# Layer-0 mixing moved into the next batch's iteration, top-k cut into four steps, and the stage plan of the loop redrawn

A Trainium2 kernel in raw Bass, reviewed for correctness before it was run.

## The reference

~~~python
import numpy as np
import jax
import jax.numpy as jnp
def _softmax(x, axis=-1):
    return jax.nn.softmax(x, axis=axis)
def _gelu(x):
    return jax.nn.gelu(x, approximate=True)
def _silu(x):
    return jax.nn.silu(x)
def _sigmoid(x):
    return jax.nn.sigmoid(x)
def _layernorm(x, axis=-1, eps=1e-05):
    m = jnp.mean(x, axis=axis, keepdims=True)
    v = jnp.var(x, axis=axis, keepdims=True)
    return (x - m) / jnp.sqrt(v + eps)
def _scatter_add(tgt, idx, src, axis=0):
    return tgt.at[idx].add(src)
def _segment_sum(src, seg, n):
    return jax.ops.segment_sum(src, seg, n)
kernel_name = 'mk_recurrent_d2_jaxref_r8_5a5467'
def setup_inputs(seed: int=0):
    np.random.seed(seed)
    _w = jnp.asarray
    def _L0_attn_setup():
        import jax, jax.numpy as jnp
        import numpy as np
        D_MODEL = 256
        NUM_HEADS = 32
        NUM_KV_GROUPS = 8
        D_K = D_MODEL // NUM_HEADS
        KV_DIM = D_K * NUM_KV_GROUPS
        B, S = (2, 256)
        key = jax.random.key(seed)
        ks = jax.random.split(key, 9)
        sd = 1.0 / np.sqrt(D_MODEL).astype(np.float32)
        return {'x': jax.random.normal(ks[0], (B, S, D_MODEL), jnp.float32), 'wq': jax.random.normal(ks[1], (D_MODEL, D_MODEL), jnp.float32) * sd, 'bq': jnp.zeros((D_MODEL,), jnp.float32), 'wk': jax.random.normal(ks[2], (D_MODEL, KV_DIM), jnp.float32) * sd, 'bk': jnp.zeros((KV_DIM,), jnp.float32), 'wv': jax.random.normal(ks[3], (D_MODEL, KV_DIM), jnp.float32) * sd, 'bv': jnp.zeros((KV_DIM,), jnp.float32), 'wo': jax.random.normal(ks[4], (D_MODEL, D_MODEL), jnp.float32) * sd, 'bo': jnp.zeros((D_MODEL,), jnp.float32)}
    _L0_attn_in = _L0_attn_setup()
    def _L0_ffn_setup():
        import jax, jax.numpy as jnp
        import numpy as np
        from jax import lax
        D_MODEL = 256
        D_CROSS = 1024
        D_RETR = 128
        D_PRIV = 128
        N_EXPERTS = 2048
        N_HEADS = 8
        K_PER_HEAD = 8
        NUM_KEYS = int(np.sqrt(N_EXPERTS))
        BATCH, SEQ = (2, 256)
        key = jax.random.key(seed)
        ks = jax.random.split(key, 10)
        s = 0.02
        return {'hidden_states': jax.random.normal(ks[0], (BATCH, SEQ, D_MODEL), jnp.float32), 'W_up': jax.random.normal(ks[1], (D_CROSS, D_MODEL), jnp.float32) * s, 'b_up': jnp.zeros((D_CROSS,), jnp.float32), 'W_down': jax.random.normal(ks[2], (D_PRIV, D_CROSS), jnp.float32) * s, 'b_down': jnp.zeros((D_PRIV,), jnp.float32), 'W_q': jax.random.normal(ks[3], (D_RETR * N_HEADS, D_PRIV), jnp.float32) * s, 'keys': jax.random.normal(ks[4], (N_HEADS, NUM_KEYS, 2, D_RETR // 2), jnp.float32) * s, 'down_embed': jax.random.normal(ks[5], (N_EXPERTS, D_PRIV), jnp.float32) * s, 'up_embed': jax.random.normal(ks[6], (N_EXPERTS, D_MODEL), jnp.float32) * s}
    _L0_ffn_in = _L0_ffn_setup()
    def _L1_attn_setup():
        import jax, jax.numpy as jnp
        import numpy as np
        B, T, C = (2, 256, 256)
        H, KVH = (16, 4)
        HD = C // H
        REP = H // KVH
        def _alibi_slopes(n_head):
            start = 2.0 ** (-2.0 ** (-(np.log2(n_head) - 3.0)))
            return jnp.asarray([start ** (i + 1) for i in range(n_head)], jnp.float32)
        key = jax.random.key(seed)
        ks = jax.random.split(key, 4)
        sc = 0.02
        return {'x': jax.random.normal(ks[0], (B, T, C), jnp.float32), 'Wq': jax.random.normal(ks[1], (C, C), jnp.float32) * sc, 'Wkv': jax.random.normal(ks[2], (C, HD * KVH * 2), jnp.float32) * sc, 'Wo': jax.random.normal(ks[3], (C, C), jnp.float32) * sc, 'bo': jnp.zeros((C,), jnp.float32)}
    _L1_attn_in = _L1_attn_setup()
    def _L1_ffn_setup():
        import jax, jax.numpy as jnp
        import numpy as np
        EPS = 1e-07
        def per_token_quant_int8(x, eps=EPS):
            absmax = jnp.max(jnp.abs(x), axis=-1, keepdims=True)
            scale = jnp.maximum(absmax, eps) / 127.0
            q = jnp.clip(jnp.round(x / scale), -128, 127).astype(jnp.int8)
            return (q, scale)
        key = jax.random.key(seed)
        k1, k2, k3, k4 = jax.random.split(key, 4)
        B, S, IN, OUT = (4, 512, 256, 256)
        x = jax.random.normal(k1, (B, S, IN), dtype=jnp.float32)
        weight = jax.random.randint(k2, (OUT, IN), -127, 128, dtype=jnp.int32).astype(jnp.int8)
        w_scale = jax.random.uniform(k3, (OUT, 1), dtype=jnp.float32) * 0.01 + 0.0001
        bias = jax.random.normal(k4, (OUT,), dtype=jnp.float32)
        return {'x': x, 'weight': weight, 'w_scale': w_scale, 'bias': bias}
    _L1_ffn_in = _L1_ffn_setup()
    _d = {'L0_attn_x': _L0_attn_in['x'], 'L0_attn_wq': _L0_attn_in['wq'], 'L0_attn_bq': _L0_attn_in['bq'], 'L0_attn_wk': _L0_attn_in['wk'], 'L0_attn_bk': _L0_attn_in['bk'], 'L0_attn_wv': _L0_attn_in['wv'], 'L0_attn_bv': _L0_attn_in['bv'], 'L0_attn_wo': _L0_attn_in['wo'], 'L0_attn_bo': _L0_attn_in['bo'], 'L0_ffn_W_up': _L0_ffn_in['W_up'], 'L0_ffn_b_up': _L0_ffn_in['b_up'], 'L0_ffn_W_down': _L0_ffn_in['W_down'], 'L0_ffn_b_down': _L0_ffn_in['b_down'], 'L0_ffn_W_q': _L0_ffn_in['W_q'], 'L0_ffn_keys': _L0_ffn_in['keys'], 'L0_ffn_down_embed': _L0_ffn_in['down_embed'], 'L0_ffn_up_embed': _L0_ffn_in['up_embed'], 'L1_attn_Wq': _L1_attn_in['Wq'], 'L1_attn_Wkv': _L1_attn_in['Wkv'], 'L1_attn_Wo': _L1_attn_in['Wo'], 'L1_attn_bo': _L1_attn_in['bo'], 'L1_ffn_weight': _L1_ffn_in['weight'], 'L1_ffn_w_scale': _L1_ffn_in['w_scale'], 'L1_ffn_bias': _L1_ffn_in['bias']}
    _x0 = _d['L0_attn_x']
    _d['L0_attn_x'] = jax.random.normal(jax.random.fold_in(jax.random.key(seed), 1), (4, 256, 256), dtype=_x0.dtype)
    del _x0
    return _d
def reference(L0_attn_x, L0_attn_wq, L0_attn_bq, L0_attn_wk, L0_attn_bk, L0_attn_wv, L0_attn_bv, L0_attn_wo, L0_attn_bo, L0_ffn_W_up, L0_ffn_b_up, L0_ffn_W_down, L0_ffn_b_down, L0_ffn_W_q, L0_ffn_keys, L0_ffn_down_embed, L0_ffn_up_embed, L1_attn_Wq, L1_attn_Wkv, L1_attn_Wo, L1_attn_bo, L1_ffn_weight, L1_ffn_w_scale, L1_ffn_bias):
    def _L0_attn_ref(x, wq, bq, wk, bk, wv, bv, wo, bo):
        import jax, jax.numpy as jnp
        import numpy as np
        D_MODEL = 256
        NUM_HEADS = 32
        NUM_KV_GROUPS = 8
        D_K = D_MODEL // NUM_HEADS
        KV_DIM = D_K * NUM_KV_GROUPS
        B, S = (2, 256)
        b, s, _ = x.shape
        Q = (x @ wq + bq).reshape(b, s, NUM_HEADS, D_K).transpose(0, 2, 1, 3)
        K = (x @ wk + bk).reshape(b, s, NUM_KV_GROUPS, D_K).transpose(0, 2, 1, 3)
        V = (x @ wv + bv).reshape(b, s, NUM_KV_GROUPS, D_K).transpose(0, 2, 1, 3)
        kv_repeat = NUM_HEADS // NUM_KV_GROUPS
        K_rep = jnp.repeat(K, kv_repeat, axis=1)
        V_rep = jnp.repeat(V, kv_repeat, axis=1)
        scale = 1.0 / jnp.sqrt(jnp.asarray(D_K, x.dtype))
        attn_scores = jnp.einsum('bhqd,bhkd->bhqk', Q, K_rep) * scale
        attn_weights = jax.nn.softmax(attn_scores, axis=-1)
        context = jnp.einsum('bhqk,bhkd->bhqd', attn_weights, V_rep)
        context = context.transpose(0, 2, 1, 3).reshape(b, s, D_MODEL)
        return context @ wo + bo
    def _L0_ffn_ref(hidden_states, W_up, b_up, W_down, b_down, W_q, keys, down_embed, up_embed):
        import jax, jax.numpy as jnp
        import numpy as np
        from jax import lax
        D_MODEL = 256
        D_CROSS = 1024
        D_RETR = 128
        D_PRIV = 128
        N_EXPERTS = 2048
        N_HEADS = 8
        K_PER_HEAD = 8
        NUM_KEYS = int(np.sqrt(N_EXPERTS))
        BATCH, SEQ = (2, 256)
        b, t, _ = hidden_states.shape
        act = jax.nn.silu
        h = act(jnp.einsum('btd,cd->btc', hidden_states, W_up) + b_up)
        h = jnp.einsum('btc,pc->btp', h, W_down) + b_down
        q = jnp.einsum('btp,rp->btr', h, W_q)
        q = q.reshape(b, t, 2, N_HEADS, D_RETR // 2).transpose(2, 0, 1, 3, 4)
        sim = jnp.einsum('pbthn,hkpn->pbthk', q, keys)
        scores, idx = lax.top_k(sim, K_PER_HEAD)
        sx, sy = (scores[0], scores[1])
        ix, iy = (idx[0], idx[1])
        all_scores = (sx[..., :, None] + sy[..., None, :]).reshape(b, t, N_HEADS, K_PER_HEAD * K_PER_HEAD)
        all_indices = (ix[..., :, None] * NUM_KEYS + iy[..., None, :]).reshape(b, t, N_HEADS, K_PER_HEAD * K_PER_HEAD)
        sc, pk = lax.top_k(all_scores, K_PER_HEAD)
        indices = jnp.take_along_axis(all_indices, pk, axis=-1)
        de = down_embed[indices]
        ue = up_embed[indices]
        z = jnp.einsum('btd,bthkd->bthk', h, de)
        z = act(z * jax.nn.softmax(sc, axis=-1))
        out = jnp.einsum('bthk,bthkd->btd', z, ue)
        return out
    def _L1_attn_ref(x, Wq, Wkv, Wo, bo):
        import jax, jax.numpy as jnp
        import numpy as np
        B, T, C = (2, 256, 256)
        H, KVH = (16, 4)
        HD = C // H
        REP = H // KVH
        def _alibi_slopes(n_head):
            start = 2.0 ** (-2.0 ** (-(np.log2(n_head) - 3.0)))
            return jnp.asarray([start ** (i + 1) for i in range(n_head)], jnp.float32)
        Bv, Tv, Cv = x.shape
        q = (x @ Wq).reshape(Bv, Tv, H, HD).transpose(0, 2, 1, 3)
        k, v = jnp.split(x @ Wkv, 2, axis=-1)
        k = k.reshape(Bv, Tv, KVH, HD).transpose(0, 2, 1, 3)
        v = v.reshape(Bv, Tv, KVH, HD).transpose(0, 2, 1, 3)
        qg = q.reshape(Bv, REP, KVH, Tv, HD)
        scores = jnp.einsum('brgtd,bgsd->brgts', qg, k) / jnp.sqrt(jnp.float32(HD))
        idx = jnp.arange(Tv)
        diff = (idx[None, :] - idx[:, None]).astype(jnp.float32)
        slopes = _alibi_slopes(H).reshape(REP, KVH)
        bias = jnp.tril(diff)[None, None] * slopes[:, :, None, None]
        causal = idx[None, :] <= idx[:, None]
        scores = jnp.where(causal[None, None, None], scores + bias[None], -jnp.inf)
        attn = jax.nn.softmax(scores, axis=-1)
        out = jnp.einsum('brgts,bgsd->brgtd', attn, v)
        out = out.reshape(Bv, H, Tv, HD).transpose(0, 2, 1, 3).reshape(Bv, Tv, Cv)
        return out @ Wo + bo
    def _L1_ffn_ref(x, weight, w_scale, bias):
        import jax, jax.numpy as jnp
        import numpy as np
        EPS = 1e-07
        def per_token_quant_int8(x, eps=EPS):
            absmax = jnp.max(jnp.abs(x), axis=-1, keepdims=True)
            scale = jnp.maximum(absmax, eps) / 127.0
            q = jnp.clip(jnp.round(x / scale), -128, 127).astype(jnp.int8)
            return (q, scale)
        q, in_scale = per_token_quant_int8(x)
        acc = jnp.einsum('bsk,nk->bsn', q, weight, preferred_element_type=jnp.int32)
        out = acc.astype(jnp.float32) * in_scale * w_scale[:, 0] + bias
        return out.astype(jnp.float16)
    x = L0_attn_x
    xn = _layernorm(x, axis=-1)
    s = _L0_attn_ref(xn, L0_attn_wq, L0_attn_bq, L0_attn_wk, L0_attn_bk, L0_attn_wv, L0_attn_bv, L0_attn_wo, L0_attn_bo)
    g = _silu(_L0_ffn_ref(xn, L0_ffn_W_up, L0_ffn_b_up, L0_ffn_W_down, L0_ffn_b_down, L0_ffn_W_q, L0_ffn_keys, L0_ffn_down_embed, L0_ffn_up_embed))
    x = x + s * g
    xn = _layernorm(x, axis=-1)
    s = _L1_attn_ref(xn, L1_attn_Wq, L1_attn_Wkv, L1_attn_Wo, L1_attn_bo)
    g = _silu(_L1_ffn_ref(xn, L1_ffn_weight, L1_ffn_w_scale, L1_ffn_bias))
    x = x + s * g
    return x
_drawn_inputs = setup_inputs
def setup_inputs(seed=0):
    import zlib
    import numpy as np
    out = dict(_drawn_inputs(seed))
    spreads = {'L0_attn_bq': (0.0, 0.8),
     'L0_attn_bk': (0.0, 2.0),
     'L0_attn_bv': (0.0, 0.8),
     'L0_attn_bo': (0.0, 2.0),
     'L0_ffn_b_up': (0.0, 0.8),
     'L0_ffn_b_down': (0.0, 0.8),
     'L1_attn_bo': (0.0, 0.8)}
    factors = {'L0_attn_wq': 8.0,
     'L0_attn_wk': 8.0,
     'L0_attn_wv': 8.0,
     'L0_attn_wo': 8.0,
     'L0_ffn_W_up': 8.0,
     'L0_ffn_W_down': 8.0,
     'L0_ffn_W_q': 8.0,
     'L0_ffn_keys': 8.0,
     'L0_ffn_down_embed': 8.0,
     'L0_ffn_up_embed': 8.0,
     'L1_attn_Wq': 39.96,
     'L1_attn_Wkv': 8.0,
     'L1_attn_Wo': 8.0,
     'L1_ffn_w_scale': 8.0,
     'L1_ffn_bias': 8.0}
    for name, (base, spread) in spreads.items():
        noise = np.random.default_rng([zlib.crc32(name.encode()), seed]).standard_normal(out[name].shape)
        drawn = base * np.exp(spread * noise) if base else spread * noise
        out[name] = jnp.asarray(drawn.astype(out[name].dtype))
    for name, factor in factors.items():
        out[name] = (out[name] * factor).astype(out[name].dtype)
    return out
~~~

## The kernel before

This version passed the check below.

Parts that the change does not touch are left out, as marked.

~~~python
import concourse.bass as bass
from concourse import mybir
from concourse.alu_op_type import AluOpType as ALU
from contextlib import ExitStack
F32 = mybir.dt.float32
BF16 = mybir.dt.bfloat16
F16 = mybir.dt.float16
I32 = mybir.dt.int32
U32 = mybir.dt.uint32
I8 = mybir.dt.int8
ACT = mybir.ActivationFunctionType
AX = mybir.AxisListType
P = 128
B, S, D = 4, 256, 256
TT = S // P
DC = D // P
H0, KV0, HD0 = 32, 8, 8
H1, KV1, HD1 = 16, 4, 16
VD = KV0 * HD0
PARTS = 3
PAIRS0 = [(a, c) for a in range(PARTS) for c in range(PARTS)]
PAIRS1 = PAIRS0[:-1]
SLOPE_ROWS = 2 * PARTS
CROSS, PRIV = 1024, 128
CB = CROSS // P
FH, TOP, NK, KD = 8, 8, 45, 64
NH = FH // 2
ROW = PRIV + D
GROUPS = TT * FH
ON_PE = 3
RING = 4
STEPS0 = H0 // 2
STEPS1 = H1 // 2
LN_EPS = 1e-5
Q_EPS = 1e-7
ROUND = 1.5 * 2.0 ** 23
RSQRT_SEED = float(0x5F3759DF)
NEWTON = 3
MASKED = -3.0e38
PLAN = [[("norm1", 0), ("norm0", 0)],
        [("qkv1", 0), ("up", 0), ("up", 1)],
        [("quant", 0), ("up", 2), ("up", 3), ("down", 0)],
        [("pair1", 0), ("pair1", 1), ("sim", 0)],
        [("pair1", 2), ("pair1", 3), ("top", 0)],
        [("pair1", 4), ("pair1", 5), ("sim", 1)],
        [("pair1", 6), ("pair1", 7), ("pair1", 8), ("pair1", 9)],
        [("fin1", 0), ("pair0", 0), ("pair0", 1)],
        [("pair0", 2), ("pair0", 3), ("top", 1)],
        [("pair0", 4), ("pair0", 5), ("keep", 0)],
        [("pair0", 6), ("pair0", 7)],
        [("pair0", 8), ("pair0", 9)],
        [("pair0", 10), ("pair0", 11), ("qkv0", 0)],
        [("pair0", 12), ("pair0", 13)],
        [("pair0", 14), ("pair0", 15)],
        [("pair0", 16), ("pair0", 17)]]
NEXT = {"norm0", "up", "down", "sim", "top", "keep", "qkv0"}
LAST = {"norm1", "qkv1", "quant", "pair1", "fin1"}
START = [("norm0", 0), ("up", 0), ("up", 1), ("up", 2), ("up", 3), ("down", 0), ("fold", 0), ("sim", 0), ("sim", 1),
         ("top", 0), ("keep", 0), ("top", 1), ("qkv0", 0)]
TAIL = [("norm1", 0), ("qkv1", 0), ("quant", 0)] + [("pair1", n) for n in range(H1 // 2 + 2)] + [("fin1", 0)]
USES = {"norm0": 1, "qkv0": 2, "up": CB // 2, "down": 1, "fold": 2, "sim": 2 * TT, "keep": 1,
        "norm1": 1, "qkv1": 2, "quant": 2, "fin1": 2, "mix0": 2}
LINKS = {"norm0": 16, "norm1": 16, "top": 16, "hand": 1, "split0": 3, "split1": 3, "group": TOP - ON_PE, "mix0": 5,
         "quant": 5, "o16": 1, "fin1": 4}
def in_turn(act_on, i, last, after):
    for s in range(GROUPS):
        act_on("group", i, s)
        for at, (stage, n) in enumerate(PLAN[s]):
            if at == 1:
                act_on("group_mid", i, s)
            if stage in NEXT:
                if after:
                    act_on(stage, i + 1, n)
            elif stage in LAST:
                if last:
                    act_on(stage, i - 1, n)
            else:
                act_on(stage, i, n)
        act_on("group_end", i, s)
    act_on("mix0", i, 0)
class Chain:
    def __init__(self, eng, sem, per_batch):
        self.eng, self.sem, self.per_batch = eng, sem, per_batch
    def begin(self, b):
        self.base, self.n = self.per_batch * b, 0
    def mark(self, ins):
        self.n += 1
        ins.then_inc(self.sem, 1)
    def settle(self, but=0):
        self.eng.wait_ge(self.sem, self.base + self.n - but)
    def hold(self, held):
        hold(self.eng, self.sem, self.base + self.n, held)
    def link(self, ins):
        self.mark(ins)
        self.settle()
    def end(self):
        assert self.n == self.per_batch, (self.n, self.per_batch)
def hold(eng, sem, value, held):
    eng.wait_ge(sem, value)
# ... lines 100 to 103 left out
def build(nc, x, consts, w, tab, out):
    ctx = ExitStack()
    with ctx:
        def sb(name, shape, dt=F32):
            return ctx.enter_context(nc.sbuf_tensor(name, shape, dt))
        def pb(name, shape, dt=F32):
            return ctx.enter_context(nc.psum_tensor(name, shape, dt))
        def sem(name):
            return ctx.enter_context(nc.semaphore(name))
# ... lines 113 to 193 left out
        scratch0 = nc.dram_tensor("scratch0", (PARTS, DC + 1, P, S), BF16, kind="Internal").ap()
        scratch1 = nc.dram_tensor("scratch1", (PARTS, DC + 1, P, S), BF16, kind="Internal").ap()
# ... lines 196 to 200 left out
        PT = sb("PT", [P, 2, 2, TT * S])
# ... lines 202 to 258 left out
        UPS_IN, SIMS_IN, ATT_IN, LATE_IN = (16 * len(tiles) for _, tiles in loads)
        STACK0_IN, STACK1_IN = 2 * 16 * len(PAIRS0), 2 * 16 * len(PAIRS1)
        HEADS, STEPS = (H0, H1), (STEPS0, STEPS1)
# ... lines 262 to 265 left out
        def _(sp):
# ... lines 267 to 277 left out
            for arrived, tiles in loads:
                for tile, src in tiles:
                    dst = tile if isinstance(tile, bass.AP) else full(tile)
                    sp.dma_start(dst, src).then_inc(arrived, 16)
            sp.wait_ge(split0_ready, 1)
            store_parts(scratch0, parts0, stored0)
            def iteration(i, last, after):
# ... lines 285 to 293 left out
                if last:
                    hold(sp, x1_ready, i, sp_held)
                sp.dma_start(full(xres), tokens(x, i)).then_inc(xres_in, 16)
                if last:
                    layer1(i - 1)
# ... lines 299 to 302 left out
            def layer1(b):
# ... lines 304 to 307 left out
                hold(sp, y_ready, b + 1, sp_held)
                sp.dma_start(tokens(out, b), full(gate)).then_inc(out_done, 16)
            iteration(0, False, True)
            with sp.Fori(1, B - 1) as i:
# ... lines 312 to 338 left out
        def _(pe):
# ... lines 340 to 342 left out
            def bank(stage, b, k):
# ... lines 344 to 348 left out
                return turn[n]
            def flip_tiles(ps, src, eye):
                for t in range(TT):
                    for c in range(DC):
                        ins = tr(ps[:, c * S + t * P:c * S + (t + 1) * P], src[:, t, c * P:(c + 1) * P], eye)
                return ins
            def nothing(b, _):
                pass
            def norm0(b, _):
                pe.wait_ge(xn0_ready, b + 1)
                flip_tiles(bank("norm0", b, 0), xn, full(ident)).then_inc(filled["norm0"], 1)
            def up(b, j):
                if j == 0:
                    pe.wait_ge(drained["norm0"], b + 1)
                ps = bank("up", b, j)
                for a in range(2):
                    for c in range(DC):
                        ins = mm(ps[:, a * S:(a + 1) * S], wup[:, c, (2 * j + a) * P:(2 * j + a + 1) * P], xnT[:, c, :],
                                 start=(c == 0), stop=(c == DC - 1))
                ins.then_inc(filled["up"], 1)
            def down(b, _):
                ps = bank("down", b, 0)
                for cb in range(CB):
                    if cb % 2 == 0:
                        pe.wait_ge(hs_ready, CB // 2 * b + cb // 2 + 1)
                    ins = mm(ps[:, 0:S], wdown[:, cb, :], hs[:, cb, :], start=(cb == 0), stop=(cb == CB - 1))
                ins.then_inc(filled["down"], 1)
            def fold(b, _):
                banks = [bank("fold", 0, 0), bank("fold", 0, 1)]
                for c in range(2 * NH):
                    for par in range(2):
                        r = slice(KD * par, KD * par + KD)
                        ins = mm(banks[par][:, c * NK:(c + 1) * NK], wqf[r, c, :], keys[r, c, :], start=True, stop=True)
                ins.then_inc(filled["fold"], 2)
                pe.wait_ge(drained["fold"], 2)
            def sim(b, t):
                if t == 0:
                    pe.wait_ge(drained["down"], b + 1)
                for par in range(2):
                    mm(bank("sim", b, 2 * t + par)[:, 0:2 * NH * NK], h2T[:, t * P:(t + 1) * P], simw[:, par, :],
                       start=True, stop=True).then_inc(filled["sim"], 1)
            def keep(b, _):
                ps = bank("keep", b, 0)
                for t in range(TT):
                    ins = tr(ps[:, t * P:(t + 1) * P], h2T[:, t * P:(t + 1) * P], full(ident))
                ins.then_inc(filled["keep"], 1)
            def qkv(stage, b, wq, wk, wv, srcT):
                ps = bank(stage, b, 0)
# ... lines 397 to 408 left out
                ins.then_inc(filled[stage], 1)
            def qkv0(b, _):
                qkv("qkv0", b, wq0, wk0, wv0, xnT)
            def norm1(b, _):
                pe.wait_ge(xn1_ready, b + 1)
                flip_tiles(bank("norm1", b, 0), xn1, full(ident)).then_inc(filled["norm1"], 1)
            def qkv1(b, _):
                pe.wait_ge(drained["norm1"], b + 1)
                qkv("qkv1", b, wq1, wk1, wv1, x1T)
            def quant(b, _):
                pe.wait_ge(qb_ready, b + 1)
                flip_tiles(bank("quant", b, 0)[:, 0:S].bitcast(BF16), qb, full(identb)).then_inc(filled["quant"], 1)
                pe.wait_ge(drained["quant"], 2 * b + 1)
                ps = bank("quant", b, 1)
                for t in range(TT):
                    for c in range(DC):
                        ins = mm(ps[:, t * D:(t + 1) * D], qbT[:, c, t * P:(t + 1) * P], w8b[:, c, :],
                                 start=(c == 0), stop=(c == DC - 1))
                ins.then_inc(filled["quant"], 1)
            def score(layer, b, m):
                if m >= 2:
# ... lines 430 to 467 left out
            def pair(layer, b, n):
# ... lines 469 to 473 left out
                if n >= 2:
                    values(layer, b, n - 2)
            def pair0(b, n):
                if n == 0:
                    pe.wait_ge(stack0_in, STACK0_IN * (b + 1))
                    pe.wait_ge(v0_ready, b + 1)
                pair(0, b, n)
            def pair1(b, n):
                if n == 0:
                    pe.wait_ge(stack1_in, STACK1_IN * (b + 1))
                    pe.wait_ge(drained["qkv1"], 2 * (b + 1))
                pair(1, b, n)
            def mix(layer, stage, b, wo):
                pe.wait_ge(heads_ready[layer], b + 1)
                flip_tiles(bank(stage, b, 0), heads, full(ident)).then_inc(filled[stage], 1)
                pe.wait_ge(drained[stage], 2 * b + 1)
                ps = bank(stage, b, 1)
                for t in range(TT):
# ... lines 492 to 494 left out
                ins.then_inc(filled[stage], 1)
            def fin1(b, _):
                mix(1, "fin1", b, wo1)
            def mix0(b, _):
                add_up(b, GROUPS - 1)
                mix(0, "mix0", b, wo0)
            def add_up(b, s):
                pe.wait_ge(diag_ready, GROUPS * b + s + 1)
                for k in range(ON_PE):
                    ins = mm(experts[:, s // FH, :], diag[:, s % 2, k, :], rows[:, s % RING, k, PRIV:ROW],
                             start=(s % FH == 0 and k == 0), stop=(s % FH == FH - 1 and k == ON_PE - 1))
                ins.then_inc(up_done, 1)
            def group_mid(b, s):
                if s >= 1:
                    add_up(b, s - 1)
            stages = {"norm0": norm0, "up": up, "down": down, "fold": fold, "sim": sim, "keep": keep, "top": nothing,
                      "qkv0": qkv0, "norm1": norm1, "qkv1": qkv1, "quant": quant, "pair0": pair0, "pair1": pair1, "fin1": fin1,
                      "mix0": mix0, "group": nothing, "group_mid": group_mid, "group_end": nothing}
            def act_on(stage, b, n):
                stages[stage](b, n)
            pe.sem_inc(up_done, RING)
            pe.wait_ge(ups_in, UPS_IN)
            for stage, n in START:
                if stage == "down":
                    pe.wait_ge(sims_in, SIMS_IN)
                if stage == "qkv0":
                    pe.wait_ge(att_in, ATT_IN)
                act_on(stage, 0, n)
            pe.wait_ge(late_in, LATE_IN)
            pe.wait_ge(halves, 2)
            pe.wait_ge(drained["qkv0"], 2)
            use[:] = 0, None, None
            in_turn(act_on, 0, False, True)
            with pe.Fori(1, B - 1) as i:
                pe.wait_ge(drained["mix0"], 2 * i)
                use[:] = 0, None, None
                in_turn(act_on, i, True, True)
            pe.wait_ge(drained["mix0"], 2 * (B - 1))
            use[:] = 0, None, None
            in_turn(act_on, B - 1, True, False)
            for stage, n in TAIL:
                act_on(stage, B - 1, n)
        @block.scalar
        def _(act):
            fn = nc.scalar.activation
            use = [0]
            def bank(stage, b, k):
                act.wait_ge(filled[stage], USES[stage] * b + k + 1)
                use[0] += 1
                return turn[(use[0] - 1) % 2]
            def copy_out(stage, b, k, dst, cols=512):
                fn(dst, bank(stage, b, k)[:, 0:cols], ACT.Copy).then_inc(drained[stage], 1)
            def norm0(b, _):
                copy_out("norm0", b, 0, xnT[:, :, :])
            def up(b, j):
                ps = bank("up", b, j)
                if j >= 2:
                    act.wait_ge(hs_ready, CB // 2 * b + j - 1)
                for a in range(2):
                    cb = 2 * j + a
                    fn(th_up[:, j % 2, a, :], ps[:, a * S:(a + 1) * S], ACT.Tanh, bias=bup_half[:, cb:cb + 1], scale=0.5)
                    ins = fn(u_up[:, j % 2, a, :], ps[:, a * S:(a + 1) * S], ACT.Identity, bias=bup[:, cb:cb + 1])
                ins.then_inc(drained["up"], 1)
            def down(b, _):
                fn(h2T[:, :], bank("down", b, 0)[:, 0:S], ACT.Identity, bias=bdown[:, 0:1], scale=0.5)\
                    .then_inc(drained["down"], 1)
            def fold(b, _):
                for par in range(2):
                    copy_out("fold", 0, par, simw[:, par, :], 2 * NH * NK)
            def sim(b, t):
                wait_from(act, topk_done, TT * b + t - 1)
                for par in range(2):
                    copy_out("sim", b, 2 * t + par, sims[:, t, par, :], 2 * NH * NK)
            def keep(b, _):
                wait_from(act, turned, b)
                copy_out("keep", b, 0, h2next[:, :, :], S)
            def topk(b, t):
                act.wait_ge(sdiff_ready, TT * b + t + 1)
                fn(full(sexp), full(sdiff), ACT.Exp).then_inc(sexp_ready, 1)
            def qkv0(b, _):
                ps = bank("qkv0", b, 0)
                for a in range(DC):
                    ins = fn(qk0[:, a, :], ps[:, a * S:(a + 1) * S], ACT.Identity, bias=bq0s[:, a:a + 1], scale=HD0 ** -0.5)
                ins.then_inc(drained["qkv0"], 1)
                ps = bank("qkv0", b, 1)
                fn(qk0[:, DC, :], ps[:, 0:S], ACT.Identity, bias=bk0[:, 0:1])
                fn(v0raw[:, :, :], ps[:, S:S + TT * VD], ACT.Copy).then_inc(drained["qkv0"], 1)
            def norm1(b, _):
                copy_out("norm1", b, 0, x1T[:, :, :])
            def qkv1(b, _):
                fn(qk1[:, 0:DC, :], bank("qkv1", b, 0)[:, :], ACT.Copy, scale=HD1 ** -0.5).then_inc(drained["qkv1"], 1)
                ps = bank("qkv1", b, 1)
                fn(qk1[:, DC, :], ps[:, 0:S], ACT.Copy)
                fn(v1[:, :, :], ps[:, S:S + TT * VD], ACT.Copy).then_inc(drained["qkv1"], 1)
            def quant(b, _):
                fn(qbT[:, :, :], bank("quant", b, 0)[:, 0:S].bitcast(BF16), ACT.Copy).then_inc(drained["quant"], 1)
                copy_out("quant", b, 1, qf[:, :, :])
                act.wait_ge(o16_ready, b + 1)
                fn(gate[:, :, :], o16[:, :, :], ACT.Tanh, scale=0.5).then_inc(gate1_ready, 1)
            def pair(layer, b, n):
                if n < STEPS[layer]:
# ... lines 596 to 605 left out
                if 1 <= n <= STEPS[layer]:
# ... lines 607 to 609 left out
                    width = TT * S if layer == 0 else P + S
                    fn(PT[:, (n - 1) % 2, :, 0:width], flipped[:, :, 0:width], ACT.Copy).then_inc(flip_drained[layer], 1)
            def pair0(b, n):
                pair(0, b, n)
            def pair1(b, n):
                pair(1, b, n)
            def fin1(b, _):
                copy_out("fin1", b, 0, headsT[:, :, :])
                copy_out("fin1", b, 1, sraw[:, :, :])
            def mix0(b, _):
                diagonals(b, GROUPS - 1)
                copy_out("mix0", b, 0, headsT[:, :, :])
                copy_out("mix0", b, 1, sraw[:, :, :])
                act.wait_ge(mixed_ready, b + 1)
                act.wait_ge(out_done, 16 * (b + 1))
                fn(gate[:, :, :], acc[:, 0, :, :], ACT.Tanh, scale=0.25).then_inc(gate_ready, 1)
            def diagonals(b, s):
                act.wait_ge(zs_ready, GROUPS * b + s + 1)
                act.wait_ge(up_done, RING + GROUPS * b + s - 1)
                for k in range(ON_PE):
                    ins = fn(diag[:, s % 2, k, :], ident[:, :], ACT.Copy, scale=zs[:, s % 2, k:k + 1])
                ins.then_inc(diag_ready, 1)
            def group(b, s):
                if s >= 1:
                    diagonals(b, s - 1)
            def group_mid(b, s):
                act.wait_ge(za_ready, GROUPS * b + s + 1)
                fn(zt[:, s % 2, :], za[:, s % 2, :], ACT.Tanh, scale=0.5).then_inc(zt_ready, 1)
            def nothing(b, _):
                pass
            stages = {"norm0": norm0, "up": up, "down": down, "fold": fold, "sim": sim, "keep": keep, "top": topk,
                      "qkv0": qkv0, "norm1": norm1, "qkv1": qkv1, "quant": quant, "pair0": pair0, "pair1": pair1,
                      "fin1": fin1, "mix0": mix0, "group": group, "group_mid": group_mid, "group_end": nothing}
            def act_on(stage, b, n):
                stages[stage](b, n)
            act.wait_ge(ups_in, UPS_IN)
            fn(bup_half[:, :], bup[:, :], ACT.Copy, scale=0.5).then_inc(halves, 1)
            act.wait_ge(halves, 1)
            for stage, n in START:
                if stage == "down":
                    act.wait_ge(sims_in, SIMS_IN)
                if stage == "qkv0":
                    act.wait_ge(att_in, ATT_IN)
                    fn(bq0s[:, :], bq0[:, :], ACT.Copy, scale=HD0 ** -0.5).then_inc(halves, 1)
                    act.wait_ge(halves, 2)
                act_on(stage, 0, n)
            act.wait_ge(late_in, LATE_IN)
            fn(full(w8b), full(w8).bitcast(I8), ACT.Copy)
            fn(identb[:, :], ident[:, :], ACT.Copy).then_inc(halves, 1)
            use[0] = 0
            in_turn(act_on, 0, False, True)
# ... lines 661 to 668 left out
        def _(dve):
            v = nc.vector
            ch = {k: Chain(dve, chain[k], LINKS[k]) for k in LINKS}
            def normalise(c, src, dst):
                for t in range(TT):
                    c.mark(v.bn_stats(stats[:, t, :], src[:, t, :]))
# ... lines 675 to 681 left out
                for _ in range(NEWTON):
                    c.link(v.tensor_tensor(newton[:, :], rstd[:, :], rstd[:, :], ALU.mult))
                    c.link(v.scalar_tensor_tensor(newton[:, :], newton[:, :], -0.5, var[:, :], ALU.mult, ALU.mult))
                    c.link(v.scalar_tensor_tensor(rstd[:, :], newton[:, :], 1.5, rstd[:, :], ALU.add, ALU.mult))
                for t in range(TT):
                    ins = v.tensor_scalar(dst[:, t, :], src[:, t, :], mv[:, t, 0:1], rstd[:, t:t + 1],
                                          ALU.subtract, ALU.mult)
                c.end()
                return ins
            def norm0(b, _):
                dve.wait_ge(x_in, 16 * (b + 1))
                ch["norm0"].begin(b)
                normalise(ch["norm0"], xnext, xn).then_inc(xn0_ready, 1)
            def up(b, j):
                dve.wait_ge(drained["up"], CB // 2 * b + j + 1)
                v.scalar_tensor_tensor(hs[:, 2 * j:2 * j + 2, :], th_up[:, j % 2, :, :], 1.0,
                                       u_up[:, j % 2, :, :], ALU.add, ALU.mult).then_inc(hs_ready, 1)
            def topk(b, t):
                c = ch["top"]
                c.begin(TT * b + t)
                hold(dve, drained["sim"], 2 * TT * b + 2 * t + 2, dve_held)
                src = sims[:, t, :, :].rearrange("p a (c k) -> p a c k", k=NK)
                for half in range(2):
                    for h in range(FH):
                        ins = v.max(top[:, half, h, :], src[:, h // NH, half * NH + h % NH, :])
                c.mark(ins)
                c.hold(dve_held)
                for half in range(2):
                    for h in range(FH):
                        ins = v.max_index(topi[:, half, h, :], top[:, half, h, :], src[:, h // NH, half * NH + h % NH, :])
                c.mark(ins)
                c.mark(v.tensor_tensor(
                    full(sums).rearrange("p h (i j) -> p h i j", j=TOP),
                    top[:, 0, :, :].unsqueeze(3).broadcast_to([P, FH, TOP, TOP]),
                    top[:, 1, :, :].unsqueeze(2).broadcast_to([P, FH, TOP, TOP]), ALU.add))
                c.hold(dve_held)
                for h in range(FH):
                    ins = v.max(best[:, h, :], sums[:, h, :])
                c.mark(ins)
                c.mark(v.tensor_scalar(topf[:, 0, :, :], topi[:, 0, :, :], float(NK), None, ALU.mult))
                c.mark(v.tensor_copy(topf[:, 1, :, :], topi[:, 1, :, :]))
                c.hold(dve_held)
                for h in range(FH):
                    ins = v.max_index(bestp[:, h, :], best[:, h, :], sums[:, h, :])
                c.mark(ins)
                v.tensor_tensor(full(sdiff), full(best), best[:, :, 0:1].broadcast_to([P, FH, TOP]),
                                ALU.subtract).then_inc(sdiff_ready, 1)
                c.settle()
                c.mark(v.tensor_scalar(bestij[:, 0, :, :], full(bestp), 3, None, ALU.logical_shift_right))
                c.mark(v.tensor_scalar(bestij[:, 1, :, :], full(bestp), 7, None, ALU.bitwise_and))
                c.settle()
                c.link(v.tensor_copy(full(bestf), full(bestij)))
                shape = [P, 2 * FH, TOP, TOP]
                c.link(v.tensor_tensor(
                    full(hot), full(bestf).rearrange("p a h k -> p (a h) k").unsqueeze(3).broadcast_to(shape),
                    iota8[:, :].unsqueeze(1).unsqueeze(1).broadcast_to(shape), ALU.is_equal))
                c.link(v.tensor_tensor(
                    full(hot), full(hot),
                    full(topf).rearrange("p a h k -> p (a h) k").unsqueeze(2).broadcast_to(shape), ALU.mult))
                c.link(v.tensor_reduce(full(picked), full(hot).rearrange("p g k i -> p (g k) i"), AX.X, ALU.add))
                wait_from(dve, idx_taken, TT * b + t - 1)
                v.tensor_tensor(inext[:, t, :], picked[:, 0, :], picked[:, 1, :], ALU.add).then_inc(topk_done, 1)
                dve.wait_ge(sexp_ready, TT * b + t + 1)
                c.link(v.tensor_reduce(full(ssum), full(sexp), AX.X, ALU.add))
# ... lines 746 to 748 left out
                c.end()
            def split(c, src, parts, free_sem, b, ready):
                c.begin(b)
                wait_from(dve, free_sem, 16 * b)
                c.link(v.tensor_copy(parts[:, 0, :, :], full(src)))
                c.link(v.tensor_tensor(full(rest), full(src), parts[:, 0, :, :], ALU.subtract))
                c.link(v.tensor_copy(parts[:, 1, :, :], full(rest)))
                v.tensor_tensor(parts[:, 2, :, :], full(rest), parts[:, 1, :, :], ALU.subtract).then_inc(ready, 1)
                c.end()
            def qkv0(b, _):
                dve.wait_ge(drained["qkv0"], 2 * (b + 1))
                split(ch["split0"], qk0, parts0, stored0, b, split0_ready)
            def hand_on(i):
                c = ch["hand"]
                c.begin(i)
                c.mark(v.tensor_copy(full(wcur), full(wnext)))
                dve.wait_ge(drained["keep"], i + 1)
                v.tensor_copy(full(h2cur), full(h2next)).then_inc(turned, 1)
                dve.wait_ge(drained["qkv0"], 2 * (i + 1))
                v.tensor_tensor(full(v0), full(v0raw), bv0[:, :].unsqueeze(1).broadcast_to([P, TT, VD]), ALU.add)\
                    .then_inc(v0_ready, 1)
                c.settle()
                dve.wait_ge(turned, i + 1)
                c.end()
            def group(b, s):
                c = ch["group"]
                c.begin(GROUPS * b + s)
                t, h, slot = s // FH, s % FH, s % RING
                dve.wait_ge(gathered[slot], 16 * TOP * (GROUPS // RING * b + s // RING + 1))
                for k in range(TOP):
                    ins = v.tensor_tensor_reduce(
                        out=zjunk[:, k, :], in0=rows[:, slot, k, 0:PRIV], in1=h2cur[:, t, :],
                        scale=1.0, scalar=0.0, op0=ALU.mult, op1=ALU.add, accum_out=z[:, s % 2, k:k + 1])
                c.link(ins)
                v.tensor_tensor(za[:, s % 2, :], z[:, s % 2, :], wcur[:, t, h, :], ALU.mult).then_inc(za_ready, 1)
            def group_end(b, s):
                c, r, t = ch["group"], s % 2, s // FH
                dve.wait_ge(zt_ready, GROUPS * b + s + 1)
                dve.wait_ge(za_ready, GROUPS * b + s + 1)
                v.scalar_tensor_tensor(zs[:, r, :], zt[:, r, :], 1.0, za[:, r, :], ALU.add, ALU.mult).then_inc(zs_ready, 1)
                dve.wait_ge(acc_done, RING + GROUPS * b + s)
                dve.wait_ge(zs_ready, GROUPS * b + s + 1)
# ... lines 791 to 801 left out
                c.end()
            def pair0(b, n):
                for m in range(2 * n, 2 * n + 2 if n < STEPS0 else 0):
                    dve.wait_ge(scores_ready[0], H0 * b + m + 1)
                    v.tensor_reduce(nmax[:, m % 4, :], scores[:, m % 2, :].rearrange("p (t k) -> p t k", k=S),
                                    AX.X, ALU.max, negate=True).then_inc(nmax_ready[0], 1)
            def pair1(b, n):
                for m in range(2 * n, 2 * n + 2 if n < STEPS1 else 0):
                    dve.wait_ge(scores_ready[1], H1 * b + m + 1)
                    for t in range(TT):
                        ins = v.tensor_reduce(nmax[:, m % 4, t:t + 1], scores[:, m % 2, t * P:(2 * t + 1) * P],
                                              AX.X, ALU.max, negate=True)
                    ins.then_inc(nmax_ready[1], 1)
            def combine(c, factor, other, bias, stage, b, res, dst):
                c.mark(v.scalar_tensor_tensor(full(gate), full(gate), 1.0, other, ALU.add, ALU.mult))
                dve.wait_ge(drained[stage], 2 * (b + 1))
                c.mark(v.tensor_tensor(full(sraw), full(sraw), bias[:, :].unsqueeze(1).broadcast_to([P, TT, D]), ALU.add))
                c.settle()
                c.link(v.scalar_tensor_tensor(full(gate), full(gate), factor, full(sraw), ALU.mult, ALU.mult))
                c.end()
                return v.tensor_tensor(full(dst), full(res), full(gate), ALU.add)
            def mix0(b, _):
                c = ch["mix0"]
                c.begin(b)
                dve.wait_ge(pv_done[0], STEPS0 * (b + 1))
                c.link(v.reciprocal(full(rinv), full(rsum)))
                v.tensor_tensor(full(heads).rearrange("p t (h d) -> p (t h) d", d=HD0),
                                outs[:, :].rearrange("p (c d) -> p c d", d=HD0),
                                full(rinv).rearrange("p t h -> p (t h)").unsqueeze(2).broadcast_to([P, TT * H0, HD0]),
                                ALU.mult).then_inc(heads_ready[0], 1)
                dve.wait_ge(acc_done, RING + GROUPS * (b + 1))
                c.link(v.tensor_tensor(acc[:, 0, :, :], acc[:, 0, :, :], acc[:, 1, :, :], ALU.add))
                dve.wait_ge(up_done, RING + GROUPS * (b + 1))
                v.tensor_tensor(acc[:, 0, :, :], acc[:, 0, :, :], full(experts), ALU.add).then_inc(mixed_ready, 1)
                dve.wait_ge(gate_ready, b + 1)
                dve.wait_ge(mixed_ready, b + 1)
                dve.wait_ge(xres_in, 16 * (b + 1))
                combine(c, 0.25, acc[:, 0, :, :], bo0, "mix0", b, xres, x1).then_inc(x1_ready, 1)
            def norm1(b, _):
                c = ch["norm1"]
                c.begin(b)
                dve.wait_ge(x1_ready, b + 1)
                normalise(c, x1, xn1).then_inc(xn1_ready, 1)
                dve.wait_ge(xn1_ready, b + 1)
                c = ch["quant"]
                c.begin(b)
                c.link(v.tensor_reduce(full(amax), full(xn1), AX.X, ALU.max, apply_absolute_value=True))
                c.link(v.tensor_scalar(full(qscale), full(amax), Q_EPS, 1.0 / 127.0, ALU.max, ALU.mult))
                c.link(v.reciprocal(full(amax), full(qscale)))
                for t in range(TT):
                    ins = v.tensor_scalar(qf[:, t, :], xn1[:, t, :], amax[:, t:t + 1], ROUND, ALU.mult, ALU.add)
                c.link(ins)
                c.link(v.tensor_scalar(full(qf), full(qf), ROUND, 127.0, ALU.subtract, ALU.min))
                v.tensor_scalar(full(qb), full(qf), -128.0, None, ALU.max).then_inc(qb_ready, 1)
                c.end()
            def qkv1(b, _):
                dve.wait_ge(drained["qkv1"], 2 * (b + 1))
                split(ch["split1"], qk1, parts1, stored1, b, split1_ready)
            def quant(b, _):
                c = ch["o16"]
                c.begin(b)
                dve.wait_ge(drained["quant"], 2 * (b + 1))
                for t in range(TT):
                    ins = v.scalar_tensor_tensor(qf[:, t, :], qf[:, t, :], qscale[:, t:t + 1], wsc[:, :],
# ... lines 866 to 869 left out
                c.end()
            def fin1(b, _):
                c = ch["fin1"]
                c.begin(b)
                dve.wait_ge(pv_done[1], STEPS1 * (b + 1))
                c.link(v.reciprocal(rinv[:, :, 0:H1], rsum[:, :, 0:H1]))
                for t in range(TT):
                    ins = v.tensor_tensor(heads[:, t, :].rearrange("p (h d) -> p h d", d=HD1),
                                          outs[:, t * D:(t + 1) * D].rearrange("p (h d) -> p h d", d=HD1),
                                          rinv[:, t, 0:H1].unsqueeze(2).broadcast_to([P, H1, HD1]), ALU.mult)
                ins.then_inc(heads_ready[1], 1)
                dve.wait_ge(gate1_ready, b + 1)
                combine(c, 0.5, full(o16), bo1, "fin1", b, x1, gate).then_inc(y_ready, 1)
            def nothing(b, _):
                pass
            stages = {"norm0": norm0, "up": up, "down": nothing, "fold": nothing, "sim": nothing, "keep": nothing,
                      "top": topk, "qkv0": qkv0, "norm1": norm1, "qkv1": qkv1, "quant": quant, "pair0": pair0,
                      "pair1": pair1, "fin1": fin1, "mix0": mix0, "group": group, "group_mid": nothing, "group_end": group_end}
            def act_on(stage, b, n):
                stages[stage](b, n)
            dve.wait_ge(ups_in, UPS_IN)
            for stage, n in START:
                if stage == "down":
                    dve.wait_ge(sims_in, SIMS_IN)
                if stage == "qkv0":
                    dve.wait_ge(att_in, ATT_IN)
                act_on(stage, 0, n)
            dve.wait_ge(late_in, LATE_IN)
            dve.sem_inc(acc_done, RING)
            hand_on(0)
            in_turn(act_on, 0, False, True)
            with dve.Fori(1, B - 1) as i:
                hand_on(i)
# ... lines 903 to 907 left out
def kernel(**inputs):
# ... lines 909 to 960 left out
    def given(name, m):
        m = np.ascontiguousarray(m)
        arrays[name] = m
        return nc.dram_tensor(name, m.shape, mybir.dt.from_np(m.dtype), kind="ExternalInput").ap()
# ... lines 965 to 968 left out
    out_ap = nc.dram_tensor("y", (B, S, D), F32, kind="ExternalOutput").ap()
# ... lines 970 to 972 left out
~~~

## The change

The end of layer 0 (`mix0`) used to run alone after the sixteen expert groups of a batch. It now becomes a `LAST` stage in the next iteration, split into `mix0` and `sum0`, so its cross-engine chain overlaps with the next groups. The expert sum goes into `x1` so that `acc` is free for the next batch's first group. Top-k is cut into four steps of one chain semaphore, spread over the groups, and the bias of `v0` becomes its own stage `bias0`, to keep the Vector queue even.

~~~diff
--- before.py
+++ after.py
@@ -36,32 +36,35 @@
 ROUND = 1.5 * 2.0 ** 23
 RSQRT_SEED = float(0x5F3759DF)
 NEWTON = 3
 MASKED = -3.0e38
-PLAN = [[("norm1", 0), ("norm0", 0)],
-        [("qkv1", 0), ("up", 0), ("up", 1)],
-        [("quant", 0), ("up", 2), ("up", 3), ("down", 0)],
-        [("pair1", 0), ("pair1", 1), ("sim", 0)],
-        [("pair1", 2), ("pair1", 3), ("top", 0)],
-        [("pair1", 4), ("pair1", 5), ("sim", 1)],
-        [("pair1", 6), ("pair1", 7), ("pair1", 8), ("pair1", 9)],
-        [("fin1", 0), ("pair0", 0), ("pair0", 1)],
-        [("pair0", 2), ("pair0", 3), ("top", 1)],
-        [("pair0", 4), ("pair0", 5), ("keep", 0)],
-        [("pair0", 6), ("pair0", 7)],
-        [("pair0", 8), ("pair0", 9)],
-        [("pair0", 10), ("pair0", 11), ("qkv0", 0)],
-        [("pair0", 12), ("pair0", 13)],
-        [("pair0", 14), ("pair0", 15)],
-        [("pair0", 16), ("pair0", 17)]]
+PLAN = [[("norm0", 0), ("mix0", 0), ("up", 0)],
+        [("up", 1), ("sum0", 0), ("norm1", 0)],
+        [("up", 2), ("qkv1", 0), ("up", 3)],
+        [("down", 0), ("quant", 0), ("pair1", 0)],
+        [("pair1", 1), ("pair1", 2), ("sim", 0)],
+        [("pair1", 3), ("pair1", 4), ("top", 0)],
+        [("pair1", 5), ("pair1", 6), ("top", 1), ("sim", 1)],
+        [("pair1", 7), ("pair1", 8), ("top", 2)],
+        [("pair1", 9), ("fin1", 0), ("top", 3), ("bias0", 0)],
+        [("pair0", 0), ("pair0", 1), ("top", 4)],
+        [("pair0", 2), ("pair0", 3), ("top", 5)],
+        [("pair0", 4), ("pair0", 5), ("top", 6)],
+        [("pair0", 6), ("pair0", 7), ("top", 7), ("pair0", 8)],
+        [("keep", 0), ("pair0", 9), ("qkv0", 0), ("pair0", 10)],
+        [("pair0", 11), ("pair0", 12), ("pair0", 13)],
+        [("pair0", 14), ("pair0", 15), ("pair0", 16), ("pair0", 17)]]
 NEXT = {"norm0", "up", "down", "sim", "top", "keep", "qkv0"}
-LAST = {"norm1", "qkv1", "quant", "pair1", "fin1"}
-START = [("norm0", 0), ("up", 0), ("up", 1), ("up", 2), ("up", 3), ("down", 0), ("fold", 0), ("sim", 0), ("sim", 1),
-         ("top", 0), ("keep", 0), ("top", 1), ("qkv0", 0)]
-TAIL = [("norm1", 0), ("qkv1", 0), ("quant", 0)] + [("pair1", n) for n in range(H1 // 2 + 2)] + [("fin1", 0)]
+LAST = {"mix0", "sum0", "norm1", "qkv1", "quant", "pair1", "fin1"}
+TOP_STEPS = 4
+START = ([("norm0", 0), ("up", 0), ("up", 1), ("up", 2), ("up", 3), ("down", 0), ("fold", 0), ("sim", 0), ("sim", 1)]
+         + [("top", n) for n in range(TOP_STEPS)] + [("keep", 0)]
+         + [("top", n) for n in range(TOP_STEPS, 2 * TOP_STEPS)] + [("qkv0", 0)])
+TAIL = ([("mix0", 0), ("sum0", 0), ("norm1", 0), ("qkv1", 0), ("quant", 0)]
+        + [("pair1", n) for n in range(H1 // 2 + 2)] + [("fin1", 0)])
 USES = {"norm0": 1, "qkv0": 2, "up": CB // 2, "down": 1, "fold": 2, "sim": 2 * TT, "keep": 1,
         "norm1": 1, "qkv1": 2, "quant": 2, "fin1": 2, "mix0": 2}
-LINKS = {"norm0": 16, "norm1": 16, "top": 16, "hand": 1, "split0": 3, "split1": 3, "group": TOP - ON_PE, "mix0": 5,
+LINKS = {"norm0": 16, "norm1": 16, "top": 16, "hand": 1, "split0": 3, "split1": 3, "group": TOP - ON_PE, "mix0": 2, "sum0": 3,
          "quant": 5, "o16": 1, "fin1": 4}
 def in_turn(act_on, i, last, after):
     for s in range(GROUPS):
         act_on("group", i, s)
@@ -76,14 +79,15 @@
                     act_on(stage, i - 1, n)
             else:
                 act_on(stage, i, n)
         act_on("group_end", i, s)
-    act_on("mix0", i, 0)
 class Chain:
     def __init__(self, eng, sem, per_batch):
         self.eng, self.sem, self.per_batch = eng, sem, per_batch
     def begin(self, b):
         self.base, self.n = self.per_batch * b, 0
+    def resume(self, b, n):
+        self.base, self.n = self.per_batch * b, n
     def mark(self, ins):
         self.n += 1
         ins.then_inc(self.sem, 1)
     def settle(self, but=0):
@@ -508,9 +512,10 @@
                 if s >= 1:
                     add_up(b, s - 1)
             stages = {"norm0": norm0, "up": up, "down": down, "fold": fold, "sim": sim, "keep": keep, "top": nothing,
                       "qkv0": qkv0, "norm1": norm1, "qkv1": qkv1, "quant": quant, "pair0": pair0, "pair1": pair1, "fin1": fin1,
-                      "mix0": mix0, "group": nothing, "group_mid": group_mid, "group_end": nothing}
+                      "mix0": mix0, "sum0": nothing, "bias0": nothing, "group": nothing, "group_mid": group_mid,
+                      "group_end": nothing}
             def act_on(stage, b, n):
                 stages[stage](b, n)
             pe.sem_inc(up_done, RING)
             pe.wait_ge(ups_in, UPS_IN)
@@ -525,12 +530,12 @@
             pe.wait_ge(drained["qkv0"], 2)
             use[:] = 0, None, None
             in_turn(act_on, 0, False, True)
             with pe.Fori(1, B - 1) as i:
-                pe.wait_ge(drained["mix0"], 2 * i)
+                pe.wait_ge(drained["qkv0"], 2 * (i + 1))
                 use[:] = 0, None, None
                 in_turn(act_on, i, True, True)
-            pe.wait_ge(drained["mix0"], 2 * (B - 1))
+            pe.wait_ge(drained["qkv0"], 2 * B)
             use[:] = 0, None, None
             in_turn(act_on, B - 1, True, False)
             for stage, n in TAIL:
                 act_on(stage, B - 1, n)
@@ -567,9 +572,12 @@
                     copy_out("sim", b, 2 * t + par, sims[:, t, par, :], 2 * NH * NK)
             def keep(b, _):
                 wait_from(act, turned, b)
                 copy_out("keep", b, 0, h2next[:, :, :], S)
-            def topk(b, t):
+            def topk(b, n):
+                if n % TOP_STEPS != TOP_STEPS - 1:
+                    return
+                t = n // TOP_STEPS
                 act.wait_ge(sdiff_ready, TT * b + t + 1)
                 fn(full(sexp), full(sdiff), ACT.Exp).then_inc(sexp_ready, 1)
             def qkv0(b, _):
                 ps = bank("qkv0", b, 0)
@@ -619,11 +627,12 @@
             def mix0(b, _):
                 diagonals(b, GROUPS - 1)
                 copy_out("mix0", b, 0, headsT[:, :, :])
                 copy_out("mix0", b, 1, sraw[:, :, :])
+            def sum0(b, _):
                 act.wait_ge(mixed_ready, b + 1)
                 act.wait_ge(out_done, 16 * (b + 1))
-                fn(gate[:, :, :], acc[:, 0, :, :], ACT.Tanh, scale=0.25).then_inc(gate_ready, 1)
+                fn(gate[:, :, :], x1[:, :, :], ACT.Tanh, scale=0.25).then_inc(gate_ready, 1)
             def diagonals(b, s):
                 act.wait_ge(zs_ready, GROUPS * b + s + 1)
                 act.wait_ge(up_done, RING + GROUPS * b + s - 1)
                 for k in range(ON_PE):
@@ -638,9 +647,10 @@
             def nothing(b, _):
                 pass
             stages = {"norm0": norm0, "up": up, "down": down, "fold": fold, "sim": sim, "keep": keep, "top": topk,
                       "qkv0": qkv0, "norm1": norm1, "qkv1": qkv1, "quant": quant, "pair0": pair0, "pair1": pair1,
-                      "fin1": fin1, "mix0": mix0, "group": group, "group_mid": group_mid, "group_end": nothing}
+                      "fin1": fin1, "mix0": mix0, "sum0": sum0, "bias0": nothing, "group": group, "group_mid": group_mid,
+                      "group_end": nothing}
             def act_on(stage, b, n):
                 stages[stage](b, n)
             act.wait_ge(ups_in, UPS_IN)
             fn(bup_half[:, :], bup[:, :], ACT.Copy, scale=0.5).then_inc(halves, 1)
@@ -695,22 +705,29 @@
             def up(b, j):
                 dve.wait_ge(drained["up"], CB // 2 * b + j + 1)
                 v.scalar_tensor_tensor(hs[:, 2 * j:2 * j + 2, :], th_up[:, j % 2, :, :], 1.0,
                                        u_up[:, j % 2, :, :], ALU.add, ALU.mult).then_inc(hs_ready, 1)
-            def topk(b, t):
-                c = ch["top"]
-                c.begin(TT * b + t)
+            def topk(b, n):
+                t = n // TOP_STEPS
+                (halves_best, halves_index, pairs_best, look_up)[n % TOP_STEPS](ch["top"], b, t, TT * b + t)
+            def half_scores(t, half, h):
+                return sims[:, t, h // NH, :].rearrange("p (c k) -> p c k", k=NK)[:, half * NH + h % NH, :]
+            def halves_best(c, b, t, turn_of):
+                c.begin(turn_of)
                 hold(dve, drained["sim"], 2 * TT * b + 2 * t + 2, dve_held)
-                src = sims[:, t, :, :].rearrange("p a (c k) -> p a c k", k=NK)
                 for half in range(2):
                     for h in range(FH):
-                        ins = v.max(top[:, half, h, :], src[:, h // NH, half * NH + h % NH, :])
+                        ins = v.max(top[:, half, h, :], half_scores(t, half, h))
                 c.mark(ins)
+            def halves_index(c, b, t, turn_of):
+                c.resume(turn_of, 1)
                 c.hold(dve_held)
                 for half in range(2):
                     for h in range(FH):
-                        ins = v.max_index(topi[:, half, h, :], top[:, half, h, :], src[:, h // NH, half * NH + h % NH, :])
+                        ins = v.max_index(topi[:, half, h, :], top[:, half, h, :], half_scores(t, half, h))
                 c.mark(ins)
+            def pairs_best(c, b, t, turn_of):
+                c.resume(turn_of, 2)
                 c.mark(v.tensor_tensor(
                     full(sums).rearrange("p h (i j) -> p h i j", j=TOP),
                     top[:, 0, :, :].unsqueeze(3).broadcast_to([P, FH, TOP, TOP]),
                     top[:, 1, :, :].unsqueeze(2).broadcast_to([P, FH, TOP, TOP]), ALU.add))
@@ -725,8 +742,10 @@
                     ins = v.max_index(bestp[:, h, :], best[:, h, :], sums[:, h, :])
                 c.mark(ins)
                 v.tensor_tensor(full(sdiff), full(best), best[:, :, 0:1].broadcast_to([P, FH, TOP]),
                                 ALU.subtract).then_inc(sdiff_ready, 1)
+            def look_up(c, b, t, turn_of):
+                c.resume(turn_of, 7)
                 c.settle()
                 c.mark(v.tensor_scalar(bestij[:, 0, :, :], full(bestp), 3, None, ALU.logical_shift_right))
                 c.mark(v.tensor_scalar(bestij[:, 1, :, :], full(bestp), 7, None, ALU.bitwise_and))
                 c.settle()
@@ -763,14 +782,15 @@
                 c.begin(i)
                 c.mark(v.tensor_copy(full(wcur), full(wnext)))
                 dve.wait_ge(drained["keep"], i + 1)
                 v.tensor_copy(full(h2cur), full(h2next)).then_inc(turned, 1)
-                dve.wait_ge(drained["qkv0"], 2 * (i + 1))
-                v.tensor_tensor(full(v0), full(v0raw), bv0[:, :].unsqueeze(1).broadcast_to([P, TT, VD]), ALU.add)\
-                    .then_inc(v0_ready, 1)
                 c.settle()
                 dve.wait_ge(turned, i + 1)
                 c.end()
+            def bias0(b, _):
+                dve.wait_ge(drained["qkv0"], 2 * (b + 1))
+                v.tensor_tensor(full(v0), full(v0raw), bv0[:, :].unsqueeze(1).broadcast_to([P, TT, VD]), ALU.add)\
+                    .then_inc(v0_ready, 1)
             def group(b, s):
                 c = ch["group"]
                 c.begin(GROUPS * b + s)
                 t, h, slot = s // FH, s % FH, s % RING
@@ -831,13 +851,17 @@
                                 ALU.mult).then_inc(heads_ready[0], 1)
                 dve.wait_ge(acc_done, RING + GROUPS * (b + 1))
                 c.link(v.tensor_tensor(acc[:, 0, :, :], acc[:, 0, :, :], acc[:, 1, :, :], ALU.add))
                 dve.wait_ge(up_done, RING + GROUPS * (b + 1))
-                v.tensor_tensor(acc[:, 0, :, :], acc[:, 0, :, :], full(experts), ALU.add).then_inc(mixed_ready, 1)
+                v.tensor_tensor(full(x1), acc[:, 0, :, :], full(experts), ALU.add).then_inc(mixed_ready, 1)
+                c.end()
+            def sum0(b, _):
+                c = ch["sum0"]
+                c.begin(b)
                 dve.wait_ge(gate_ready, b + 1)
                 dve.wait_ge(mixed_ready, b + 1)
                 dve.wait_ge(xres_in, 16 * (b + 1))
-                combine(c, 0.25, acc[:, 0, :, :], bo0, "mix0", b, xres, x1).then_inc(x1_ready, 1)
+                combine(c, 0.25, full(x1), bo0, "mix0", b, xres, x1).then_inc(x1_ready, 1)
             def norm1(b, _):
                 c = ch["norm1"]
                 c.begin(b)
                 dve.wait_ge(x1_ready, b + 1)
@@ -883,9 +907,9 @@
             def nothing(b, _):
                 pass
             stages = {"norm0": norm0, "up": up, "down": nothing, "fold": nothing, "sim": nothing, "keep": nothing,
                       "top": topk, "qkv0": qkv0, "norm1": norm1, "qkv1": qkv1, "quant": quant, "pair0": pair0,
-                      "pair1": pair1, "fin1": fin1, "mix0": mix0, "group": group, "group_mid": nothing, "group_end": group_end}
+                      "pair1": pair1, "fin1": fin1, "mix0": mix0, "sum0": sum0, "bias0": bias0, "group": group, "group_mid": nothing, "group_end": group_end}
             def act_on(stage, b, n):
                 stages[stage](b, n)
             dve.wait_ge(ups_in, UPS_IN)
             for stage, n in START:
~~~

## The check

The check is the build for the chip, then a run in the instruction-level simulator with its race detector on. The run must end, and the outputs must be finite and agree with the reference within bounds. The ways it can end:

A. it passes
B. a data race: two accesses to the same memory (SBUF, PSUM or DRAM) that nothing orders, a PSUM bank conflict among them
C. a semaphore race: a wait that different increments can meet, or an increment or clear that is not ordered with a wait and can change what the wait sees
D. deadlock or hang: instructions wait on each other for ever, whether the build finds the cycle, the simulator stops, or the run times out
E. NaN or inf turns up in an output or on the way
F. wrong values: finite, but they differ from the reference by more than the check allows
G. a read of memory that was never written or still holds another tile's data, or an access out of bounds
H. the build refuses the kernel: no space, an operand or instruction that the hardware rules do not allow, or a check of the builder such as low-precision accumulation
I. the chip stops the program with an error

## The review, before the run

The greatest risk is state of batch i-1 that now stays live while iteration i starts. The Vector order in group 0 is `hand_on(i)`, `group(i,0)`, `norm0(i+1)`, `mix0(i-1)`, `up(i+1,0)`, `group_end(i,0)`.

**acc.** `mix0(i-1)` reads it last in `v.tensor_tensor(full(x1), acc[:, 0, :, :], full(experts), ALU.add)`. The next writer is `group_end(i,0)`. Before touching `acc` it writes `zs` and waits `zs_ready`, an increment from a later Vector instruction, so the read is finished.

**experts (PSUM).** `add_up(i-1,15)` now runs in PE's `mix0`, and `add_up(i,0)` with `start=True` runs in `group_mid(i,1)`, so PE order is right. Vector reads after `up_done >= RING + 16*i`. The overwrite needs `diag_ready >= 16i+1`, which follows `zs_ready` of `group_end(i,0)`, after the read.

**diag, zs, zt.** `diagonals(i-1,15)` now follows ACT's `group_mid(i,0)`. It reads `zs[:,1]`, next written in `group_end(i,1)`, which waits for the `zt_ready` of `group_mid(i,1)`, later on ACT. `diag[:,1]` waits for `add_up(i-1,13)`.

**rows.** The slot-3 gather for (i,3) should need `add_up(i-1,15)`, issued in group 0. Groups 0 to 2 of batch i need only the earlier `add_up(i-1,12..14)`, so there is no cycle.

**x1.** The last reader of the old value is `fin1(i-2)`, in the preceding iteration. Vector writes the sum, ACT reads it after `mixed_ready`, and Vector rewrites it after `gate_ready` and the settled first mark. `xres` is reloaded only after `x1_ready >= i`, so `sum0(i-1)` still finds its own rows.

**gate.** `out_done >= 16*(b+1)` names the same transfer as before. The passing version ran this wait one iteration earlier with the same count.

**outs, rsum, heads, PT.** `mix0(i-1)` still lies between `pair0(i-1)` and `pair1(i-1)` on all three engines. PE waits `heads_ready[0]` before it can overwrite `outs`.

**v0 and v0raw.** `bias0(i)` runs in group 8, and `pair0(i,0)` in group 9 waits `v0_ready`. ACT rewrites `v0raw` in group 13, after `group_mid(i,13)` waited for a `za_ready` that follows `bias0` on Vector. `v0` is rewritten after `mix0(i-1)` waited `pv_done[0]`. `bias0` is in neither set, so it runs for every batch.

**Turn banks.** Both counters reset each iteration and walk the same plan. The last bank users are now the two of `qkv0` in group 13, because pair stages use other banks. So `drained["qkv0"] >= 2*(i+1)` frees both. START gives 2 and iterations 0 to 2 give 6, which is the `2*B` = 8 awaited before the last iteration.

**Chains.** Top marks: 1 in the first step, 2 after the second, 7 after the third, then `resume(turn_of, 7)`. The visible marks reach 14, and the unshown lines supplied the last two before. `mix0` has two links; `sum0` has two marks and one link in `combine`. These match `LINKS`.

**Top-k scratch.** All four steps of t=0 end in group 8 and t=1 starts in group 9. `sims[:,0]` and `sims[:,1]` are refilled only after `topk_done`, which comes from the last step. ACT's Exp sits in the same slot as `look_up`, after `sdiff_ready`.

**Plan.** pair1 0..9 and pair0 0..17 each appear once, in order, and all three stage tables know `sum0` and `bias0`. When `norm0` is skipped, `group_mid` still runs, since `at == 1` is tested first. TAIL starts with `mix0` and `sum0`.

**Deadlock.** PE's `add_up(i-1,15)` needs ACT, which first needs `xn0_ready` and `za_ready`; Vector has produced both before `mix0(i-1)`. SP's `hold(sp, x1_ready, i, sp_held)` is now met in group 1 of iteration i. `norm0(i+1)` precedes it and needs the `xnext` load, so that load must come before this hold. The old order already forced it before `layer1(i-1)`, and only the `xres` load lies between.

The least trusted place is the unshown start of SP's `iteration`. A hold there on a `mix0` result ahead of the `xnext` load would hang. A hold on pair progress is the natural one and does no harm.

Numerics are unchanged: the same sums go to another tile.

A 86%, B 4%, C 1%, D 5%, E 0.5%, F 2%, G 0.5%, H 0.7%, I 0.3%.

Forecast: A.

## The result

The version passed the check.

## Why

The pass is the evidence that the orders below were enough. Each one can be read from the printed lines, except where noted.

**Expert sum.** `mix0(i-1)` now runs in group 0 of iteration i and `sum0(i-1)` in group 1. Between them Vector runs `group_end(i,0)`, which by its wait on `acc_done` makes the next batch's first use of `acc` (the lines that write `acc` are not printed). The sum therefore goes to `x1`: `v.tensor_tensor(full(x1), acc[:, 0, :, :], full(experts), ALU.add)`. ACT's Tanh and `combine` then read `x1`, not `acc`. Had those two readers kept `acc[:, 0, :, :]`, they would have raced with the next batch or read its partial sum (not run).

**`x1` written twice.** Vector writes the sum, and ACT reads it after `mixed_ready`. Vector's final write follows `dve.wait_ge(gate_ready, b + 1)` and the `c.settle()` that covers the multiply reading `x1`. The old `x1` was last read by `fin1(i-2)`, in group 8 of the iteration before.

**`experts` in PSUM.** PE restarts accumulation with `add_up(i,0)` in `group_mid(i,1)`, which waits for `diag_ready` 16i+1. ACT gives that after `zs_ready` 16i+1, from `group_end(i,0)`. On Vector, `group_end(i,0)` follows the read of `experts`.

**Turn banks.** The last two bank uses of an iteration were those of `mix0`; now they are the two of `qkv0` in group 13, since `USES` has no entry for the pair stages (PE's own pair code is mostly not printed). The new wait is `pe.wait_ge(drained["qkv0"], 2 * (i + 1))`. START gives 2 and iteration 0 gives 2 more, so trip i = 1 finds the 4 it asks for. Iterations 0 to 2 bring the total to 8, which is `2 * B`.

The old wait, `drained["mix0"], 2 * i`, would have hung (not run). In code order the PE wait stands first and PE's own `mix0(i-1)` comes later in group 0. For i = 1 the wait asks for 2, and no `mix0` has yet been issued.

**Chains.** `mix0` makes two links. `sum0` makes two marks and one link in `combine`. `LINKS` says 2 and 3. The top steps stand at 1, 2 and 7 marks, and `resume` takes 1, 2 and 7. With a slip in the last `resume`, or with the old 5 for `mix0`, `assert self.n == self.per_batch` would have stopped the build (not run). All four steps of t = 0 finish in group 8 before t = 1 begins in group 9, so the shared scratch never serves two turns at once.

**`v0`.** `bias0(i)` runs in group 8, and PE's `pair0(i,0)` waits for `v0_ready` in group 9. ACT refills `v0raw` in group 13, after a `za_ready` that follows `bias0` on Vector.

**Not settled.** The sync engine's iteration is mostly not printed, and neither is the code that issues the gathers. The pass shows that their waits fit the later `mix0` and `sum0`, but not by which lines. Nor does it say whether the kernel became faster.

## On a chip

The simulator pass does not settle how near-ties in the top-k, or values near a rounding edge in the int8 step, come out on a chip. The Trainium skill's "ScalarE: Activation LUTs" says that table results are not exact in fp32 (Exp was measured up to 165 ULP off). Whether the overlap saves time on a chip is not shown either.

## The review in hindsight

The forecast was right. The deciding step was to list, in Vector order, what runs in group 0 of the next iteration, and then to follow each value that stays live across the boundary: `acc`, `experts`, `diag`, `rows`, `x1`, `v0`. For `acc` and `experts` it named a line that orders the last read before the next write.

The bank count was done with numbers too. "START gives 2 and iterations 0 to 2 give 6, which is the `2*B` = 8" settles the changed wait before the last iteration, and the changed wait in the loop follows from the same counts.

It put its main doubt where the code is not printed, at the start of the sync engine's iteration, and gave a hang 5%. The run shows that no wait there blocks for ever.

One thing was left thin. The review says that the sum is taken into another tile, but does not say that `group_end(i,0)` falls between `mix0` and `sum0`, which is why that tile is needed. It follows from the Vector order it wrote down together with `sum0` in group 1.

## What to carry to other kernels

When a stage moves into the next loop trip, list every tile and bank that now stays live across the boundary, and find the line that orders its last read before the next trip's first write. A wait at the top of the loop that stands for the last users of a resource must be renamed and recounted when the plan's last users change; left with its old count on a stage that now runs later in the same trip on the same engine, it waits for itself. When a chain of counted increments is cut into steps, check the count at each cut and the total at the end.
